# A change to a kernel

A Trainium2 kernel in raw Bass. Each change is traced through the code before it is run; then its result is given, and at the end why.

## The inputs

The reference program's inputs, by name, type and shape:

~~~text
x: float32 [64, 32, 512]
itok_Bx16_0_63: int32 [64, 16]
itok_B_207_1644: int32 [64]
itok_B_0_7: int32 [64]
itok_B_0_23: int32 [64]
itok_B_4_50: int32 [64]
L0_cond_Wq: float32 [4096, 512]
L0_cond_Wk: float32 [1024, 512]
L0_cond_Wv: float32 [1024, 512]
L0_cond_Wo: float32 [512, 4096]
L0_cond_q_norm_w: float32 [128]
L0_cond_k_norm_w: float32 [128]
L0_cond_k_cache: float32 [64, 32, 8, 128]
L0_cond_v_cache: float32 [64, 32, 8, 128]
L1_cond_W: float32 [512, 512]
L1_cond_Wr: float32 [8, 512]
L1_cond_A: float32 [8, 16, 512]
L1_cond_B: float32 [8, 512, 16]
L2_cond_W: float32 [512, 512]
L2_cond_b: float32 [512]
L2_cond_lora_As: float32 [32, 512, 16]
L2_cond_lora_Bs: float32 [32, 16, 512]
L3_cond_A: float32 [64, 512, 16]
L3_cond_B: float32 [64, 16, 512]
~~~

## The kernel

This version passes the check below. Parts that the changes do not touch are left out, as marked.

~~~python
from contextlib import ExitStack
import numpy as np
import concourse.bass as bass
from concourse import mybir
from concourse.alu_op_type import AluOpType as ALU
ACT = mybir.ActivationFunctionType
AX = mybir.AxisListType
F32 = mybir.dt.float32
F32R = mybir.dt.float32r
I32 = mybir.dt.int32
U32 = mybir.dt.uint32
P = 128
B, S, D = 64, 32, 512
DC = D // P
TOK = B * S
TB = P // S
NT = TOK // P
HQ, HK, HD = 32, 8, 128
REP = HQ // HK
NPP, PSIZE, PAGES = 16, 32, 64
L = NPP * PSIZE
KEYS = L + S
KC = L // P
ROWS = REP * S
QUARTER = 4
SLICE = 512
NQ, NK, NV = HQ * HD // SLICE, HK * HD // SLICE, HK * HD // SLICE
NSL = NQ + NK + NV
HS = SLICE // HD
SLOTS = NPP + 2
O_BYTES = 2 * HK * ROWS * 4
WO_EARLY = 24
HI_EARLY = 20
SPLIT_FROM = 6
HALF = HD // 2
# ... lines 36 to 43 left out
ER = E * R1
LOWS = TB * R2
CH = 8
# ... lines 47 to 51 left out
def at_least(engine, sem, value):
    if not (isinstance(value, int) and value <= 0):
        engine.wait_ge(sem, value)
# ... lines 55 to 58 left out
def decoder(nc, x_t, x_rows, w_qkv, wo_t, q_norm_w, k_norm_w, inv_freq, k_pages, v_rows, block_table, seqlens,
            lang, slot2, slot3, w1_t, wr_a_t, b1_rows, w2_t, bias2, a2_rows, b2_rows, b3_rows, a3_rows, out):
    with ExitStack() as whole:
        def sem(name):
            return whole.enter_context(nc.semaphore(name))
        ident = whole.enter_context(nc.sbuf_tensor("ident", [P, P], F32))
        wo_start = nc.sbuf_base
        wo_early = whole.enter_context(nc.sbuf_tensor("wo_early", [P, WO_EARLY, D], F32))
# ... lines 67 to 71 left out
        q_dram = nc.dram_tensor("q_spill", (B, HD, HQ * S), F32, kind="Internal").ap()
        k_dram = nc.dram_tensor("k_spill", (B, HD, HK * S), F32, kind="Internal").ap()
        v_dram = nc.dram_tensor("v_spill", (TOK, HK * HD), F32, kind="Internal").ap()
        o_dram = nc.dram_tensor("o_spill", (B, HD, HQ * S), F32, kind="Internal").ap()
        with nc.Block() as block, ExitStack() as ctx:
            def sb(name, shape, dt=F32):
                return ctx.enter_context(nc.sbuf_tensor(name, shape, dt))
# ... lines 79 to 94 left out
            def load_keys(sp, b, par):
                sp.dma_start(k_t[:, par, NPP].rearrange("p g n -> p (g n)"),
                             k_dram[bass.ds(b, 1)].rearrange("b d n -> (b d) n")).then_inc(qk_in[par], 16)
# ... lines 98 to 100 left out
                for i in range(NPP):
                    sp.dma_start(k_t[:, par, i].rearrange("p g n -> p (g n)"),
                                 k_pages[bass.ds(page[i], 1)].rearrange("b d n -> (b d) n")).then_inc(qk_in[par], 16)
            def load_queries(sp, b, par):
                sp.dma_start(q_t[:, par].rearrange("p g n -> p (g n)"),
                             q_dram[bass.ds(b, 1)].rearrange("b d n -> (b d) n")).then_inc(qk_in[par], 16)
            def name_values(b, par):
                nc.gpsimd.tensor_add(v_row[:, par], page_row[:, bass.ds(b * KC, KC)],
                                     in_page_i[:, :].broadcast_to([P, KC])).then_inc(v_named, 1)
            def gather_values(pool, par, c):
                pool.indirect_dma_start(
                    out=v_c[:, par, c], out_offset=None, in_=v_rows[:, :],
                    in_offset=bass.IndirectOffsetOnAxis(ap=v_row[:, par, c:c + 1], axis=0)).then_inc(v_in[par], 16)
            raw = nc.alloc_sbuf_tensor_at("raw", [P, 2, TB * CH * S], F32, offset=q_start)
            place = [k_start]
            def after(name, shape, halves=""):
                at, n = place[0], int(np.prod(shape[1:])) * 4
# ... lines 118 to 139 left out
            def load_chunk(sp, t, c):
                src = o_dram[bass.ds(t * TB, TB), :, c * CH * S:(c + 1) * CH * S]
# ... lines 142 to 148 left out
            def split_lower(dve, t, c):
                dve.wait_ge(o_hi_done, t * NCH + c + 1)
                nc.vector.tensor_tensor(o_lo[:, c % 2].rearrange("p h (b s) -> p b h s", s=S),
                                        raw[:, c % 2].rearrange("p (b h s) -> p b h s", b=TB, s=S),
                                        o_hi[:, c % 2].bitcast(F32).rearrange("p h (b s) -> p b h s", s=S),
                                        ALU.subtract).then_inc(o_split, 1)
            def load_x(sp, t):
                sp.dma_start(x1[:, :], x_rows[bass.ds(t * P, P), :]).then_inc(x_rows_in, 16)
# ... lines 157 to 168 left out
            projected, copied = project(nc, block, sem, ident, *tables, q_t, k_t, v_c, v_named, wo_early, wo_start, stored, loads, x_t, w_qkv, q_norm_w, k_norm_w,
                    inv_freq, block_table, seqlens, q_dram, k_dram, v_dram)
            own_summed = attend(nc, block, sem, projected, copied, ident, *tables, q_t, k_t, v_c, qk_in, v_in, v_named, wo_early, wo_in, lo_early, hi_early,
# ... lines 172 to 175 left out
            finish(nc, block, sem, own_summed, ident, wo_early, wo_in, lo_early, hi_early, early_split, o_stored, buffers, q_start, early_bytes,
                   raw_in, x_rows_in, w_small_in, load_chunk, load_x, load_weights, split_upper, split_lower, lang, slot2, slot3, a2_rows, b2_rows, b3_rows, a3_rows, out)
def project(nc, block, sem, ident, seq_f, pages, page_row, in_page_i, key_index, q_t, k_t, v_c, v_named, wo_early, wo_start, stored, loads,
# ... lines 179 to 181 left out
    KIND = ["q" if i < NQ else "k" if i < NQ + NK else "v" for i in ORDER]
    TILES = NSL * NT
    GROUPS = NT // QUARTER
    QKS = (NQ + NK) * NT
    assert KIND[0] == KIND[-1] == "v" and "v" not in KIND[1:-1]
    with ExitStack() as ctx:
        def sb(name, shape, dt=F32):
            return ctx.enter_context(nc.sbuf_tensor(name, shape, dt))
# ... lines 190 to 224 left out
        normed = sb("normed", [P, 2, HS, HD])
# ... lines 226 to 231 left out
        flip = [ctx.enter_context(nc.psum_tensor(f"flip{i}", [P, SLICE], F32)) for i in range(2)]
# ... lines 233 to 291 left out
        def _(sp):
# ... lines 293 to 307 left out
            def first_batch(par):
                if par == 0:
                    for i in range(2):
                        sp.wait_ge(stored[i], 16 * (NSL - 1) * GROUPS // 2)
# ... lines 312 to 314 left out
                    split_wait(sp, NSL - 1)
# ... lines 316 to 321 left out
            def store(s, g):
                buf, i = stage[:, g % 2], ORDER[s]
                last = (s * GROUPS + g + 1) * QUARTER
                if KIND[s] == "v":
                    sp.wait_ge(staged_v, v_before(last))
                    at = (i - NQ - NK) * SLICE
# ... lines 328 to 330 left out
                else:
                    sp.wait_ge(staged_qk, qk_before(last))
                    to, at = (q_dram, i * HS * S) if KIND[s] == "q" else (k_dram, (i - NQ) * HS * S)
                    dst = to[g * QUARTER * TB:(g + 1) * QUARTER * TB, :, at:at + HS * S]
                    sp.dma_start(dst.rearrange("b d n -> d b n"),
                                 buf.rearrange("p (b n) -> p b n", n=HS * S)).then_inc(stored[g % 2], 16)
            for s in range(NSL):
                follow_weights(s)
                for g in range(GROUPS):
                    store(s, g)
                    if s == NSL - 1 and g < 2:
                        first_batch(g)
        @block.gpsimd
        def _(pool):
            nc.gpsimd.memset(ident[:, :], 0.0).then_inc(ident_done, 1)
            pool.wait_ge(ident_done, 1)
            nc.gpsimd.affine_select(out=ident[:, :], in_=ident[:, :], compare_op=ALU.not_equal, fill=1.0,
# ... lines 348 to 353 left out
            nc.gpsimd.iota(key_i[:, :], [[1, L]], base=0, channel_multiplier=0).then_inc(iota_done, 1)
# ... lines 355 to 359 left out
            def split(s, c):
                par = s % 2
                if c == 0:
                    w_landed(pool, s)
                    at_least(pool, mm_done, NT * (s - 1))
# ... lines 365 to 368 left out
            def table(to, trig, w, done):
                nc.gpsimd.tensor_mul(to, trig[:, :, :], w.unsqueeze(1).broadcast_to([P, NT, HALF])).then_inc(done, 1)
            def key_table(k):
# ... lines 372 to 375 left out
                to, trig, w = ((straight["k"][:, :, 0:HALF], cos, norm_k[:, 0:HALF]),
                               (cos, cos, norm_k[:, HALF:HD]),
                               (crossed["k"][:, :, 0:HALF], sin, minus_norm[:, 1]),
                               (sin, sin, norm_k[:, 0:HALF]))[k]
                table(to, trig, w, tables_k)
# ... lines 381 to 386 left out
            table(crossed["q"][:, :, HALF:HD], sin, norm_q[:, 0:HALF], crossed_q_done)
# ... lines 388 to 390 left out
            def cross(n):
# ... lines 392 to 395 left out
                at_least(pool, roped_done, m - 1)
                cr = crossed[kind(n)]
                for lo, hi in ((0, HALF), (HALF, 0)):
                    last = nc.gpsimd.tensor_mul(
                        part_c[:, i, :, lo:lo + HALF], normed[:, i, :, hi:hi + HALF],
                        cr[:, t, lo:lo + HALF].unsqueeze(1).broadcast_to([P, HS, HALF]))
                last.then_inc(crossed_done, 1)
            for n in range(NT, TILES + 2):
# ... lines 404 to 406 left out
                if t in (3, 6, 9, 12) and s < NSL:
                    split(s, t // 3 - 1)
            pool.wait_ge(roped_done, QKS)
            for i in range(2):
                pool.wait_ge(stored[i], 16 * (NSL - 1) * GROUPS // 2)
# ... lines 412 to 414 left out
            for par in range(2):
                for c in range(KC):
                    gather_values(pool, par, c)
        @block.scalar
        def _(act):
            def upper(k):
# ... lines 421 to 425 left out
                nc.scalar.activation(x_hi[:, :, cols], x_raw[:, q % 2, :, raw], ACT.Copy).then_inc(x_hi_done, 1)
# ... lines 427 to 429 left out
            def wait_stage(n):
                if n % QUARTER == 0:
                    g = group_of(n)
                    at_least(act, stored[g % 2], 16 * (g // 2))
# ... lines 434 to 436 left out
            def stage_turned(n):
                act.wait_ge(flipped, qk_before(n) + 1)
                wait_stage(n)
                nc.scalar.activation(stage_of(n).rearrange("p (b h s) -> p b h s", h=HS, s=S),
                                     flip[n % 2][:, :].rearrange("p (h b s) -> p b h s", h=HS, s=S), ACT.Copy)\
                    .then_inc(staged_qk, 1)
            def stage_values(n):
                act.wait_ge(mm_done, n + 1)
                wait_stage(n)
                nc.scalar.activation(stage_of(n), acc_of(n)[:, :], ACT.Copy).then_inc(staged_v, 1)
            def drain(n):
                m, i = qk_before(n), n % 2
                act.wait_ge(summed, m + 1)
                nc.scalar.activation(rms[:, i], sumsq[:, i], ACT.Sqrt, bias=eps[:, 0:1], scale=1.0 / HD)\
                    .then_inc(rooted, 1)
                act.wait_ge(rstd_done, m + 1)
                at_least(act, roped_done, m - 1)
                for h in range(HS):
                    last = nc.scalar.activation(normed[:, i, h], acc_of(n)[:, h * HD:(h + 1) * HD], ACT.Copy,
                                                scale=rstd[:, i, h:h + 1])
                last.then_inc(drained, 1)
            def square(n):
                act.wait_ge(mm_done, n + 1)
                nc.scalar.activation(squares[:, n % 2], acc_of(n)[:, :].rearrange("p (h d) -> p h d", d=HD),
                                     ACT.Square).then_inc(squared, 1)
            upper(0)
            for c in range(DC):
                act.wait_ge(w_first[c], 16)
                nc.scalar.activation(w_hi[:, 0, c], w_raw[:, 0, c], ACT.Copy).then_inc(w_hi_done, 1)
# ... lines 466 to 481 left out
        def _(dve):
# ... lines 483 to 487 left out
            def lower(k):
                cols, q, raw = piece(k)
                dve.wait_ge(x_hi_done, k + 1)
                nc.vector.tensor_tensor(x_lo[:, :, cols], x_raw[:, q % 2, :, raw], x_hi[:, :, cols].bitcast(F32),
                                        ALU.subtract).then_inc(x_split, 1)
            nc.vector.memset(eps[:, :], RMS_EPS)
            lower(0)
            for c in (0, 2):
                dve.wait_ge(w_hi_done, c + 1)
                nc.vector.tensor_tensor(w_lo[:, 0, c], w_raw[:, 0, c], w_hi[:, 0, c].bitcast(F32), ALU.subtract)\
# ... lines 498 to 504 left out
            for i in range(TB):
                q = slice(PSIZE * i, PSIZE * (i + 1))
                last = nc.vector.tensor_scalar(pos[q, :], seq_f[q, i::TB], in_page[q, 0:1], None, ALU.add)
            link(last)
            link(nc.vector.tensor_tensor(angle, pos.unsqueeze(2).broadcast_to([P, NT, HALF]),
                                         freq.unsqueeze(1).broadcast_to([P, NT, HALF]), ALU.mult))
            link(nc.vector.tensor_scalar(turns, angle, 1.0 / TWO_PI, ROUND, ALU.mult, ALU.add))
            lower(4)
            link(nc.vector.tensor_scalar(turns, turns, ROUND, None, ALU.subtract))
            link(nc.vector.scalar_tensor_tensor(out=reduced, in0=turns, scalar=-TWO_PI_HI, in1=angle,
                                                op0=ALU.mult, op1=ALU.add))
            link(nc.vector.scalar_tensor_tensor(out=reduced, in0=turns, scalar=-TWO_PI_LO, in1=reduced,
                                                op0=ALU.mult, op1=ALU.add))
# ... lines 518 to 520 left out
            link(nc.vector.tensor_scalar(turns, reduced, TWO_PI / 4, -TWO_PI, ALU.is_gt, ALU.mult))
# ... lines 522 to 525 left out
            for i, norm in enumerate((norm_q, norm_k)):
                nc.vector.tensor_scalar(minus_norm[:, i], norm[:, HALF:HD], -1.0, None, ALU.mult).then_inc(minus_done, 1)
            for i in range(TB):
                q = slice(PSIZE * i, PSIZE * (i + 1))
                nc.vector.tensor_scalar(page_row[q, :].rearrange("p (b c) -> p b c", c=KC),
                                        pages[q, :].rearrange("p (b c i) -> p b c i", c=KC, i=TB)[:, :, :, i],
                                        float(PSIZE), None, ALU.mult)
# ... lines 533 to 535 left out
            for half in (slice(0, HALF), slice(HALF, HD)):
                nc.vector.tensor_tensor(straight["q"][:, :, half], cos, norm_q[:, half].unsqueeze(1).broadcast_to([P, NT, HALF]),
                                        ALU.mult).then_inc(straight_q_done, 1)
            dve.wait_ge(straight_q_done, 2)
            def go_straight(n):
# ... lines 541 to 543 left out
                at_least(dve, roped_done, m)
                dve.wait_ge(drained, m + 1)
                nc.vector.tensor_tensor(part_s[:, :, :], normed[:, i],
                                        straight[kind(n)][:, t].unsqueeze(1).broadcast_to([P, HS, HD]),
                                        ALU.mult).then_inc(straight_done, 1)
# ... lines 549 to 552 left out
            def add(n):
# ... lines 554 to 556 left out
                at_least(dve, flipped, m - 1)
# ... lines 558 to 572 left out
        def _(pe):
            pe.wait_ge(ident_done, 2)
            def first_tile():
                toks, bank = slice(0, P), acc_of(0)[:, :]
                pe.wait_ge(x_hi_done, 1)
                for c in range(DC):
                    pe.wait_ge(w_hi_done, c + 1)
                    pe.matmul(bank, x_hi[:, c, toks], w_hi[:, 0, c], start=c == 0, stop=False)
                pe.wait_ge(x_split, 1)
                for c in range(DC):
                    pe.matmul(bank, x_lo[:, c, toks], w_hi[:, 0, c], start=False, stop=False)
                pe.wait_ge(first_split, DC)
                for c in range(DC):
                    last = pe.matmul(bank, x_hi[:, c, toks], w_lo[:, 0, c], start=False, stop=c == DC - 1)
                last.then_inc(mm_done, 1)
            def multiply(n):
# ... lines 589 to 597 left out
                bank, toks = acc_of(n)[:, :], slice(t * P, (t + 1) * P)
                for c in range(DC):
                    pe.matmul(bank, x_hi[:, c, toks], w_hi[:, s % 2, c], start=c == 0, stop=False)
                    pe.matmul(bank, x_hi[:, c, toks], w_lo[:, s % 2, c], start=False, stop=False)
                    last = pe.matmul(bank, x_lo[:, c, toks], w_hi[:, s % 2, c], start=False, stop=c == DC - 1)
                last.then_inc(mm_done, 1)
            def turn(n):
                m, i = qk_before(n), n % 2
                pe.wait_ge(roped_done, m + 1)
                at_least(pe, staged_qk, m - 1)
                for h in range(HS):
                    last = pe.transpose(flip[i][:, h * P:(h + 1) * P], roped[:, i, h], ident[:, :])
                last.then_inc(flipped, 1)
            first_tile()
            for n in range(1, TILES):
                multiply(n)
                if is_qk(n - 3):
                    turn(n - 3)
        return mm_done, staged_v
def attend(nc, block, sem, projected, copied, ident, seq_f, pages, page_row, in_page_i, key_index, q_t, k_t, v_c, qk_in, v_in, v_named, wo_early,
           wo_in, lo_early, hi_early, hi_early_done, early_split, stored, o_stored, loads, load_chunk, load_first, load_late, split_upper,
           split_lower, wo_t, v_dram, o_dram):
    UNITS = 2 * HK
    PAIRS = B // 2
    BANK = 512
    CUT = 9
    LOW = 2
    QUAD = P // S
# ... lines 626 to 644 stand in the diff
        pt_a = [ps(f"pt_a{i}", [P, BANK]) for i in range(2)]
# ... lines 646 to 657 stand in the diff
        masked_in = sem("mask_built")
        masked = sem("masked")
        weighed = sem("weighed")
        inverted = sem("inverted")
        normed = sem("weights_normed")
        turned = sem("weights_turned")
        pt_a_out = sem("pt_a_out")
        pt_b_out = sem("pt_b_out")
        summed = sem("values_summed")
        own_summed = sem("own_values_summed")
        o_out = sem("o_out")
        QK_DMAS = 2 + NPP
        WO_WITH = [range(0, 0), range(0, 2 * HS, HS), range(2 * HS, 4 * HS, HS), range(4 * HS, WO_EARLY, HS)]
        def over_pairs(engine, emit, tail):
            for p in range(PAIRS):
                emit(p, p == 0)
            tail(PAIRS)
# ... lines 675 to 685 stand in the diff
                             o_t[:, par].rearrange("p g n -> p (g n)")).then_inc(o_stored[par], 16)
            def emit(p):
# ... lines 688 to 710 stand in the diff
            for par in range(2):
                sp.wait_ge(o_stored[par], 16 * TB // 2)
            for c in range(2):
                load_chunk(sp, 0, c)
            store(B - 2, 0)
            load_first(sp)
            sp.wait_ge(summed, (B - 1) * HK)
            store(B - 1, 1)
# ... lines 719 to 726 stand in the diff
                pool.wait_ge(hi_early_done, h + 1)
                nc.gpsimd.tensor_sub(lo_early[:, h], wo_early[:, h], hi_early[:, h].bitcast(F32)).then_inc(early_split, 1)
            def emit(p):
                for par in range(2):
                    b = p * 2 + par
                    pool.wait_ge(summed, (b - 1) * HK)
                    name_values(b, par)
                    pool.wait_ge(v_named, b + 1)
                    for c in range(KC):
                        at_least(pool, summed, (b - 1) * HK + c)
                        gather_values(pool, par, c)
                    if SPLIT_FROM <= b < SPLIT_FROM + HI_EARLY:
                        split_weights(b - SPLIT_FROM)
            for p in range(1, PAIRS):
                emit(p)
        @block.scalar
        def _(act):
# ... lines 744 to 757 stand in the diff
                                     o_banks[quad % 2][:, :], ACT.Copy).then_inc(o_out, 1)
# ... lines 759 to 764 stand in the diff
                        o_evacuate(n // QUAD - 2)
                    act.wait_ge(masked, n + 1)
                    nc.scalar.activation(probs[:, j % SLOTS_P], probs[:, j % SLOTS_P], ACT.Exp, scale=-1.0,
                                         bias=neg_max[:, j % 2:j % 2 + 1],
                                         accum_out=row_sum[:, j % 2:j % 2 + 1]).then_inc(weighed, 1)
            def tail(p):
                n = p * UNITS
                pt_evacuate(n - 3, (n - 3) % 2)
                o_evacuate(n // QUAD - 2)
# ... lines 774 to 777 left out
                o_evacuate(n // QUAD - 1)
            over_pairs(act, emit, tail)
        @block.vector
        def _(dve):
            def pt_evacuate(n, i):
                dve.wait_ge(turned, n + 1)
                at_least(dve, summed, n - 1)
                nc.vector.tensor_copy(p_t[:, i, 0:LOW].rearrange("p c n -> p (c n)"), pt_a[i][:, 0:LOW * ROWS])\
                    .then_inc(pt_a_out, 1)
# ... lines 787 to 798 stand in the diff
                    nc.vector.memset(mask[:, :, L:KEYS], 0.0).then_inc(own_unmasked, 1)
                    dve.wait_ge(own_unmasked, 1)
                for j in range(UNITS):
                    n = p * UNITS + j
                    par, g, i = j // HK, j % HK, j % 2
                    if g == 0:
                        b = p * 2 + par
                        nc.vector.tensor_scalar(mask[:, par, 0:L], key_index[:, :], seq_f[:, bass.ds(b, 1)], NEG,
                                                ALU.is_ge, ALU.mult).then_inc(masked_in, 1)
                        dve.wait_ge(masked_in, b + 1)
                    at_least(dve, turned, n - SLOTS_P + 1)
                    dve.wait_ge(scored, n + 1)
                    nc.vector.tensor_tensor_reduce(out=probs[:, j % SLOTS_P], in0=s_run, in1=mask[:, par], scale=-SCALE,
                                                   scalar=3.0e38, op0=ALU.add, op1=ALU.min,
                                                   accum_out=neg_max[:, i:i + 1]).then_inc(masked, 1)
                    if n >= LAG:
                        pt_evacuate(n - LAG, (n - LAG) % 2)
# ... lines 816 to 828 stand in the diff
                    split_lower(dve, 0, c)
            over_pairs(dve, emit, tail)
        @block.tensor
        def _(pe):
            def score(n, p, j):
                par, g = j // HK, j % HK
                if g == 0:
                    pe.wait_ge(qk_in[par], 16 * QK_DMAS * (p + 1))
                at_least(pe, masked, n)
                if n == 0:
                    pe.wait_ge(copied, NV * NT - 2)
                for columns, slots in ((slice(BANK - CUT * PSIZE, BANK), slice(0, CUT)),
                                       (slice(BANK, BANK - CUT * PSIZE + KEYS), slice(CUT, NPP + 1))):
                    last = pe.matmul(s_bank[:, columns].rearrange("p (s t) -> p s t", t=PSIZE), q_t[:, par, g],
                                     k_t[:, par, slots, g], start=True, stop=True)
                last.then_inc(scored, 1)
            def weigh_values(n):
                par, g, i = n // HK % 2, n % HK, n % 2
                if g == 0:
                    pe.wait_ge(v_in[par], 16 * KC * (n // UNITS + 1))
                if n % QUAD == 0:
                    at_least(pe, o_out, n // QUAD - 1)
                pe.wait_ge(pt_a_out, n + 1)
                for c in range(KC):
                    if c == LOW:
                        pe.wait_ge(pt_b_out, n + 1)
                    last = pe.matmul(o_of(n), v_c[:, par, c, g * HD:(g + 1) * HD], p_t[:, i, c], start=n % QUAD == 0 and c == 0, stop=False)
                last.then_inc(summed, 1)
# ... lines 857 to 904 stand in the diff
           raw_in, x_rows_in, w_small_in, load_chunk, load_x, load_weights, split_upper, split_lower, lang, slot2, slot3, a2_rows, b2_rows, b3_rows, a3_rows, out):
    GATE_STEPS = 10
    assert R2 == R3
    with ExitStack() as ctx:
        def sb(name, shape, dt=F32):
            return ctx.enter_context(nc.sbuf_tensor(name, shape, dt))
        def ps(name, shape):
            return ctx.enter_context(nc.psum_tensor(name, shape, F32))
        raw, wo_late, lo_late, w1, w1_lo, o_hi, o_lo, o_split, wr_a, b1, b1_lo, bias, x1, up2, up2_lo, down2 = buffers
# ... lines 914 to 926 left out
        low = sb("low", [P, ER])
# ... lines 928 to 958 left out
        turn = ps("turn", [P, D])
# ... lines 960 to 983 left out
        def of_heads(early, late, h0, h1):
            return early[:, h0:h1] if h1 <= WO_EARLY else late[:, h0 - WO_EARLY:h1 - WO_EARLY]
# ... lines 986 to 996 left out
        def _(sp):
            def follow_chunk(t, c):
                at_least(sp, o_split, t * NCH + c - 1)
                load_chunk(sp, t, c)
            def gather(t, i, wait):
                rows_d, rows_u = (a2_rows, b3_rows)[i], (b2_rows, a3_rows)[i]
                down, up = (down2, down3)[i], ups[i][0]
                _, slot = nc.values_load_multi_w_load_instructions(
                    slots[0:1, bass.ds(t, 1), i].rearrange("o t a -> o (t a)"), engines=[mybir.EngineType.SP],
# ... lines 1006 to 1008 left out
                for a in range(TB):
                    sp.dma_start(down[:, a].rearrange("p c r -> p (c r)"),
                                 rows_d[bass.ds(slot[a], 1)].rearrange("s p n -> (s p) n")).then_inc(down_in[i], 16)
                    for first in (0, LOWS):
                        sp.dma_start(up[first + R2 * a:first + R2 * (a + 1), :],
                                     rows_u[bass.ds(slot[a], 1)].rearrange("s r n -> (s r) n")).then_inc(up_in[i], 16)
            def store(t):
                sp.wait_ge(x4_done, t + 1)
                sp.dma_start(out[bass.ds(t * P, P), :], x[:, :]).then_inc(out_stored, 16)
# ... lines 1018 to 1026 left out
            for par in range(2):
                sp.wait_ge(o_stored[par], 16 * (B // 2))
            for c in range(NCH - 1):
                follow_chunk(1, c)
            def follow(t, ahead):
                follow_chunk(t + 1, NCH - 1)
                if ahead:
# ... lines 1034 to 1036 left out
                if ahead:
                    follow_chunk(t + 2, 1)
                gather(t + 1, 0, True)
                if ahead:
                    follow_chunk(t + 2, 2)
                store(t)
                gather(t + 1, 1, True)
            with sp.Fori(0, NT - 2) as t:
                follow(t, True)
            follow(NT - 2, False)
            store(NT - 1)
# ... lines 1048 to 1054 stand in the diff
            pool.wait_ge(own_set, 2)
            for own, scale in ((own2, LORA_SCALING), (own3, 1.0)):
                for a in range(TB):
                    nc.gpsimd.memset(own[S * a:S * (a + 1), a, :], scale).then_inc(own_set, 1)
            pool.wait_ge(own_set, 2 + 2 * TB)
            for k in POOL_PIECES:
                pool.wait_ge(wo_hi_done, k - FIRST_PIECE + 1)
                low_half, whole_piece, high_half = wo_lower(k)
                nc.gpsimd.tensor_sub(low_half, whole_piece, high_half).then_inc(wo_split_pool, 1)
# ... lines 1064 to 1077 left out
            with pool.Fori(0, NT) as t:
# ... lines 1079 to 1082 left out
        def _(act):
            def upper(t, c):
                at_least(act, chunk_done, t * NCH + c - 1)
                split_upper(act, t, c)
            def x_turn_out(t, layer):
                act.wait_ge(x_turned, t * LAYERS + layer + 1)
                nc.scalar.activation(x_t[:, :, :].rearrange("p c n -> p (c n)"), turn[:, :], ACT.Copy).then_inc(xt_out, 1)
                if layer < 2:
                    nc.scalar.activation(xt_hi[:, :, :].rearrange("p c n -> p (c n)"), turn[:, :], ACT.Copy).then_inc(xt_hi_done, 1)
            def low_turn_out(t, layer):
                n = 2 * low_width(layer)
                act.wait_ge(low_turned, t * LAYERS + layer + 1)
                nc.scalar.activation(low_t[:, :, :].rearrange("p i n -> p (i n)")[:, 0:n], turn[:, 0:n], ACT.Copy)\
                    .then_inc(low_out, 1)
            def upper_up(t, i):
                up, up_hi, _ = ups[i]
                act.wait_ge(up_in[i], (t + 1) * 16 * 2 * TB)
                nc.scalar.activation(up_hi[:, :], up[:, :], ACT.Copy).then_inc(up_hi_done[i], 1)
            def chain(t, ahead, beyond):
# ... lines 1102 to 1107 left out
                if ahead:
                    upper(t + 1, 2)
                x_turn_out(t, 1)
                if ahead:
# ... lines 1112 to 1120 left out
            for k in PIECES:
# ... lines 1122 to 1124 left out
                nc.scalar.activation(hi_late[:, h0:h0 + WO_PIECE], wo_raw(k), ACT.Copy).then_inc(wo_hi_done, 1)
# ... lines 1126 to 1128 left out
            for par in range(2):
                act.wait_ge(o_stored[par], 16 * (B // 2))
            nc.scalar.activation(w1_hi[:, :, :], w1[:, :, :], ACT.Copy).then_inc(w_hi_done, 1)
            nc.scalar.activation(b1_hi[:, :], b1[:, :], ACT.Copy).then_inc(w_hi_done, 1)
            nc.scalar.activation(w2_hi[:, :, :], w2[:, :, :], ACT.Copy).then_inc(w_hi_done, 1)
            upper(1, 0)
            upper(1, 1)
            with act.Fori(0, NT - 2) as t:
# ... lines 1137 to 1140 left out
        def _(dve):
            def lower(t, c):
                split_lower(dve, t, c)
            def lower_x(t, layer):
                dve.wait_ge(xt_hi_done, t * 2 + layer + 1)
                nc.vector.tensor_tensor(xt_lo[:, :, :], x_t[:, :, :], xt_hi[:, :, :].bitcast(F32), ALU.subtract)\
                    .then_inc(xt_lo_done, 1)
            def halve_low(t, layer):
# ... lines 1149 to 1152 left out
                nc.vector.tensor_tensor(low_halves[:, n:2 * n], low[:, 0:n], low_halves[:, 0:n].bitcast(F32), ALU.subtract)\
# ... lines 1154 to 1157 left out
            def chain(t, par, before, ahead, beyond):
# ... lines 1159 to 1170 left out
                if ahead:
                    lower(t + 1, 1)
                link(nc.vector.tensor_scalar(lang_bias[:, :], expert[:, :], lang_f[:, bass.ds(t, 1)], LANG_BIAS,
                                             ALU.is_equal, ALU.mult))
# ... lines 1175 to 1178 left out
                nc.vector.tensor_tensor(gap[:, :], top[:, 1:2], highest[:, :], ALU.subtract).then_inc(gap_done, 1)
# ... lines 1180 to 1183 left out
                link(nc.vector.tensor_scalar(denom[:, :], ratio[:, :], 1.0, 1.0 / MOE_SCALING, ALU.add, ALU.mult))
                link(nc.vector.reciprocal(gate[:, 0:1], denom[:, :]))
                link(nc.vector.tensor_tensor(gate[:, 1:2], gate[:, 0:1], ratio[:, :], ALU.mult))
                link(nc.vector.tensor_scalar(gates1[:, :], expert[:, :], top_f[:, 0:1], gate[:, 0:1], ALU.is_equal, ALU.mult))
                link(nc.vector.tensor_scalar(gates[:, :], expert[:, :], top_f[:, 1:2], gate[:, 1:2], ALU.is_equal, ALU.mult))
# ... lines 1189 to 1191 left out
                nc.vector.tensor_tensor(low[:, :].rearrange("p (e r) -> p e r", r=R1),
                                        slim[:, E:E + ER].rearrange("p (e r) -> p e r", r=R1),
                                        gates[:, :].unsqueeze(2).broadcast_to([P, E, R1]), ALU.mult).then_inc(low_step, 1)
                halve_low(t, 0)
                if ahead:
                    lower(t + 1, 2)
                dve.wait_ge(wide_done, t * LAYERS + 1)
                at_least(dve, out_stored, t * 16)
# ... lines 1200 to 1202 left out
                nc.vector.tensor_tensor(low[:, 0:LOWS], slim[:, 0:LOWS], own2[:, :, :].rearrange("p a r -> p (a r)"),
                                        ALU.mult).then_inc(low_step, 1)
                halve_low(t, 1)
                if ahead:
# ... lines 1207 to 1213 left out
                nc.vector.tensor_tensor(low[:, 0:LOWS], slim[:, 0:LOWS], own3[:, :, :].rearrange("p a r -> p (a r)"),
                                        ALU.mult).then_inc(low_step, 1)
                halve_low(t, 2)
            for k in PIECES:
                if k in DVE_PIECES:
                    dve.wait_ge(wo_hi_done, k - FIRST_PIECE + 1)
                    low_half, whole_piece, high_half = wo_lower(k)
                    nc.vector.tensor_tensor(low_half, whole_piece, high_half, ALU.subtract).then_inc(wo_split, 1)
# ... lines 1222 to 1229 left out
            for par in range(2):
                dve.wait_ge(o_stored[par], 16 * (B // 2))
            chain(0, 0, False, True, True)
            with dve.Fori(0, (NT - 4) // 2) as p:
# ... lines 1234 to 1239 left out
        HEAD_START = 4
        @block.tensor
        def _(pe):
            def heads(t, par, h0, h1):
                for h in range(h0, h1):
# ... lines 1245 to 1261 left out
                    last = pe.matmul(projs[par][:, :], o_lo[:, c % 2, i], upper, start=False, stop=h == HQ - 1)
                    if i == CH - 1:
                        last.then_inc(chunk_done, 1)
            def chain(t, par, ahead, beyond):
                at = [HEAD_START]
                def fill(n):
                    for h in range(at[0], at[0] + n):
                        if h < HQ and ahead:
# ... lines 1270 to 1272 left out
                    at[0] += n
                for layer, (residual, done) in enumerate(((x1, x1_done), (x, x2_done), (x, x3_done))):
                    pe.wait_ge(done, t + 1)
                    for c in range(DC):
                        last = pe.transpose(turn[:, c * P:(c + 1) * P], residual[:, c * P:(c + 1) * P], ident[:, :])
                    last.then_inc(x_turned, 1)
# ... lines 1279 to 1282 left out
                    for c in range(DC):
                        if layer == 0:
                            last = pe.matmul(slim[:, 0:E + ER], x_t[:, c], wr_a[:, c], start=c == 0, stop=c == DC - 1)
                        else:
                            last = pe.matmul(slim[:, 0:LOWS], x_t[:, c], (down2, down3)[layer - 1][:, :, c, :],
                                             start=c == 0, stop=c == DC - 1)
                    last.then_inc(slim_done, 1)
                    if layer < 2:
                        w_hi, w_lo = ((w1_hi, w1_lo), (w2_hi, w2_lo))[layer]
                        if layer == 0:
                            at_least(pe, x4_done, t)
# ... lines 1294 to 1305 left out
                    for i in range(2 * low_width(layer) // P):
                        last = pe.transpose(turn[:, i * P:(i + 1) * P], low_halves[:, i * P:(i + 1) * P].bitcast(F32), ident[:, :])
                    last.then_inc(low_turned, 1)
                    fill((3, 3, 4)[layer])
                    pe.wait_ge(low_out, t * LAYERS + layer + 1)
                    if layer == 0:
# ... lines 1312 to 1315 left out
                        last = pe.matmul(wide[:, :], low_t[:, 1], b1_hi[:, :], start=False, stop=True)
                    else:
# ... lines 1318 to 1320 left out
                        last = pe.matmul(wide[:, :], low_t[:, 0], up_lo[:, :], start=False, stop=True)
                    last.then_inc(wide_done, 1)
                    fill((2, 2, 0)[layer])
                assert at[0] == HQ + HEAD_START
# ... lines 1325 to 1328 left out
            with pe.Fori(0, (NT - 4) // 2) as p:
# ... lines 1330 to 1334 left out
def kernel(**inputs):
# ... lines 1336 to 1343 left out
    exponent = np.arange(0, HD, 2, dtype=np.float32) / np.float32(HD)
    arrays = {
        "x_t": chunked(x).reshape(P, DC, 4, TOK // 4).transpose(2, 0, 1, 3),
        "x_rows": x,
        "w_qkv": chunked(w).reshape(P, DC, NSL, SLICE).transpose(2, 0, 1, 3),
# ... lines 1349 to 1377 left out
~~~

## The check

Each version is built for the chip and then run in the instruction-level simulator with its race detector on. The run must end, and the outputs must be finite and agree with the reference within bounds. A version can fail by a data race, a semaphore race, a deadlock, NaN or inf, wrong values, a read of memory that it has not written, or a refusal by the build. The simulator fills memory that was never written with NaN and refuses most reads of bytes that still belong to an earlier tile. The race detector takes semaphore waits and drains, with what follows from them, as order. Queue order serves between TensorE's matmuls and transposes, except in the row-tile case below; on another engine it does not order a compute instruction's write after an earlier compute instruction's read, whatever the distance. It also counts as data races, when nothing orders them, two engines on one PSUM bank and 32-partition quadrant, reads included; two matmuls from different row tiles of one tiling mode into one bank and quadrant; and two Pool instructions in which different Q7 cores both read or both write the same 16 partitions, the cores being counted from each operand's start partition. A wait on an engine's compute instruction covers its earlier compute instructions. Most reads of SBUF or PSUM bytes last written under another tensor's name are refused, padding included.

## Change 1, to the kernel above

~~~diff
--- before.py
+++ after.py
@@ -626,19 +626,22 @@
     QUADS = HK // QUAD
     SLOTS_P = QUAD
     LAG = 3
+    FIRST_VALUES, VALUES_AT = 2, 5
     with ExitStack() as ctx:
         def sb(name, shape, dt=F32):
             return ctx.enter_context(nc.sbuf_tensor(name, shape, dt))
         def ps(name, shape):
             return ctx.enter_context(nc.psum_tensor(name, shape, F32))
-        v_own = sb("v_own", [P, 2, HK * HD])
+        v_raw = sb("v_raw", [S, 2, HK * HD])
+        v_own = sb("v_own", [P, 2, HK * HD], F32R)
         mask = sb("mask", [P, 2, KEYS])
         probs = sb("probs", [P, SLOTS_P, KEYS])
-        own = sb("own", [P, 2, QUAD, S])
+        own = sb("own", [P, SLOTS_P, QUAD, S], F32R)
         neg_max = sb("neg_max", [P, 2])
         row_sum = sb("row_sum", [P, 2])
         inv_sum = sb("inv_sum", [P, 2])
-        p_t = sb("p_t", [P, 2, KC + 1, ROWS])
+        p_t = sb("p_t", [P, 2, KC, ROWS])
+        own_t = sb("own_t", [P, 2, ROWS], F32R)
         o_t = nc.alloc_sbuf_tensor_at("o_t", [P, 2, HK, ROWS], F32, offset=o_start(nc))
         s_bank = ps("s_bank", [P, 2 * BANK])
         s_run = s_bank[:, BANK - CUT * PSIZE:BANK - CUT * PSIZE + KEYS]
@@ -646,12 +649,14 @@
         pt_b = [ps(f"pt_b{i}", [P, BANK]) for i in range(2)]
         o_banks = [ps(f"o_bank{i}", [P, BANK]) for i in range(2)]
         def own_of(n):
-            return own[:, n // QUAD % 2].rearrange("p u s -> p (u s)")
+            return own[:, n % SLOTS_P].rearrange("p k s -> p (k s)").bitcast(F32)
         def is_last(n):
             return n % QUAD == QUAD - 1
         assert nc.sbuf_base <= hi_start(nc)
         load_keys, load_queries, name_values, gather_values = loads
-        v_own_in = [sem("v_own_in0"), sem("v_own_in1")]
+        v_raw_in = [sem("v_raw_in0"), sem("v_raw_in1")]
+        v_hi_done, v_lo_done = sem("v_hi_done"), sem("v_lo_done")
+        own_hi_done, own_out = sem("own_hi_done"), sem("own_weights_out")
         own_cleared = sem("own_cleared")
         own_unmasked = sem("own_unmasked")
         scored = sem("scored")
@@ -675,11 +680,9 @@
         @block.sync
         def _(sp):
             def load_v_own(b, par):
-                at_least(sp, own_summed, (b - 1) * QUADS)
-                for a in range(QUAD):
-                    to = v_own[a * S:(a + 1) * S, par].rearrange("p (q a d) -> p q a d", a=QUAD, d=HD)[:, :, a]
-                    src = v_dram[bass.ds(b * S, S), :].rearrange("s (q a d) -> s q a d", a=QUAD, d=HD)[:, :, a]
-                    sp.dma_start(to, src).then_inc(v_own_in[par], 16)
+                at_least(sp, v_lo_done, b - 1)
+                at_least(sp, v_hi_done, 2 * (b - 1))
+                sp.dma_start(v_raw[:, par], v_dram[bass.ds(b * S, S), :]).then_inc(v_raw_in[par], 16)
             def store(b, par):
                 sp.wait_ge(o_out, b * QUADS + QUADS)
                 sp.dma_start(o_dram[bass.ds(b, 1)].rearrange("b d n -> (b d) n"),
@@ -688,23 +691,28 @@
                 for par in range(2):
                     b = p * 2 + par
                     early = isinstance(b, int)
+                    first = early and b < len(WO_WITH)
                     if not (early and b < 2):
                         sp.wait_ge(scored, (b - 1) * HK)
                         load_keys(sp, b, par)
                         load_queries(sp, b, par)
-                    load_v_own(b, par)
-                    if early:
+                    if early and b == 0:
+                        load_v_own(b, par)
+                    if not (early and b == B - 1):
+                        load_v_own(b + 1, 1 - par)
+                    if first:
                         for h in WO_WITH[b]:
                             sp.dma_start(wo_early[:, h:h + HS], wo_t[:, h:h + HS, :]).then_inc(wo_in, 16)
                     if not (early and b < 2):
                         store(b - 2, par)
             for i in range(2):
                 sp.wait_ge(stored[i], 16 * NSL * (NT // QUARTER) // 2)
-            sp.wait_ge(own_cleared, 2)
+            sp.wait_ge(projected, NSL * NT)
             emit(0)
             emit(1)
-            with sp.Fori(2, PAIRS) as p:
+            with sp.Fori(2, PAIRS - 1) as p:
                 emit(p)
+            emit(PAIRS - 1)
             sp.wait_ge(scored, (B - 1) * HK)
             load_late(sp)
             sp.wait_ge(scored, B * HK)
@@ -719,8 +727,8 @@
         @block.gpsimd
         def _(pool):
             pool.wait_ge(projected, NSL * NT)
-            for par in range(2):
-                nc.gpsimd.memset(v_own[:, par], 0.0).then_inc(own_cleared, 1)
+            nc.gpsimd.memset(v_own[3 * S:4 * S, :, :], 0.0).then_inc(own_cleared, 1)
+            nc.gpsimd.memset(own[:, :, 3], 0.0).then_inc(own_cleared, 1)
             def split_weights(h):
                 pool.wait_ge(wo_in, 16 * (WO_EARLY // HS))
                 nc.gpsimd.tensor_copy(hi_early[:, h], wo_early[:, h]).then_inc(hi_early_done, 1)
@@ -744,14 +752,21 @@
             def pt_evacuate(n, i):
                 act.wait_ge(turned, n + 1)
                 at_least(act, summed, n - 1)
-                upto = KC + 1 if is_last(n) else KC
-                if is_last(n):
-                    at_least(act, own_summed, n // QUAD)
-                nc.scalar.activation(p_t[:, i, LOW:upto].rearrange("p c n -> p (c n)"), pt_b[i][:, 0:(upto - LOW) * ROWS],
+                nc.scalar.activation(p_t[:, i, LOW:KC].rearrange("p c n -> p (c n)"), pt_b[i][:, 0:(KC - LOW) * ROWS],
                                      ACT.Copy).then_inc(pt_b_out, 1)
+                at_least(act, own_summed, n - 1)
+                nc.scalar.activation(own_t[:, i], pt_b[i][:, (KC - LOW) * ROWS:(KC - LOW + 1) * ROWS], ACT.Copy)\
+                    .then_inc(own_out, 1)
+            def upper_values(b):
+                act.wait_ge(v_raw_in[b % 2], 16 * (b // 2 + 1))
+                at_least(act, own_summed, (b - 1) * HK)
+                if b < 2:
+                    act.wait_ge(projected, NSL * NT)
+                for k in range(2):
+                    nc.scalar.activation(v_own[k * S:(k + 1) * S, b % 2], v_raw[:, b % 2], ACT.Copy).then_inc(v_hi_done, 1)
             def o_evacuate(quad):
                 b, q = quad // QUADS, quad % QUADS
-                act.wait_ge(own_summed, quad + 1)
+                act.wait_ge(own_summed, (quad + 1) * QUAD)
                 if q == 0:
                     at_least(act, o_stored[b % 2], b // 2 * 16)
                 nc.scalar.activation(o_t[:, b % 2, q * QUAD:(q + 1) * QUAD].rearrange("p g n -> p (g n)"),
@@ -759,6 +774,10 @@
             def emit(p, first):
                 for j in range(UNITS):
                     n = p * UNITS + j
+                    if n == FIRST_VALUES:
+                        upper_values(0)
+                    if n % HK == VALUES_AT and n // HK + 1 < B:
+                        upper_values(n // HK + 1)
                     if n >= LAG:
                         pt_evacuate(n - LAG, (n - LAG) % 2)
                     if n >= 2 * QUAD and n % QUAD == 0:
@@ -787,12 +806,19 @@
             def invert(n, i):
                 dve.wait_ge(weighed, n + 1)
                 nc.vector.reciprocal(inv_sum[:, i:i + 1], row_sum[:, i:i + 1]).then_inc(inverted, 1)
-            def normalise(j):
+            def normalise(n, j):
                 inverse = inv_sum[:, j % 2:j % 2 + 1]
-                nc.vector.tensor_scalar(own[:, j // QUAD % 2, j % QUAD], probs[:, j % SLOTS_P, L:KEYS], inverse, None, ALU.mult)\
+                i, of_own = j % SLOTS_P, probs[:, j % SLOTS_P, L:KEYS]
+                nc.vector.tensor_scalar(own[:, i, 0:3:2], of_own.unsqueeze(1).broadcast_to([P, 2, S]), inverse, None, ALU.mult)\
+                    .then_inc(own_hi_done, 1)
+                nc.vector.tensor_scalar(probs[:, i, 0:L], probs[:, i, 0:L], inverse, None, ALU.mult).then_inc(normed, 1)
+                dve.wait_ge(own_hi_done, n + 1)
+                nc.vector.scalar_tensor_tensor(own[:, i, 1], of_own, inverse, own[:, i, 0].bitcast(F32), ALU.mult, ALU.subtract)\
                     .then_inc(normed, 1)
-                nc.vector.tensor_scalar(probs[:, j % SLOTS_P, 0:L], probs[:, j % SLOTS_P, 0:L], inverse, None, ALU.mult)\
-                    .then_inc(normed, 1)
+            def lower_values(b):
+                dve.wait_ge(v_hi_done, 2 * b + 2)
+                nc.vector.tensor_tensor(v_own[2 * S:3 * S, b % 2], v_raw[:, b % 2], v_own[0:S, b % 2].bitcast(F32), ALU.subtract)\
+                    .then_inc(v_lo_done, 1)
             def emit(p, first):
                 if first:
                     dve.wait_ge(projected, NSL * NT)
@@ -816,13 +842,17 @@
                     if n >= 1:
                         invert(n - 1, 1 - i)
                         dve.wait_ge(inverted, n)
-                        normalise((j - 1) % UNITS)
+                        normalise(n - 1, (j - 1) % UNITS)
+                    if n == FIRST_VALUES:
+                        lower_values(0)
+                    if n % HK == VALUES_AT + 1 and n // HK + 1 < B:
+                        lower_values(n // HK + 1)
             def tail(p):
                 n = p * UNITS
                 pt_evacuate(n - 3, (n - 3) % 2)
                 invert(n - 1, 1)
                 dve.wait_ge(inverted, n)
-                normalise(UNITS - 1)
+                normalise(n - 1, UNITS - 1)
                 for m in (n - 2, n - 1):
                     pt_evacuate(m, m % 2)
                 for c in range(2):
@@ -857,48 +887,44 @@
             def o_of(n):
                 at = n % QUAD * ROWS
                 return o_banks[n // QUAD % 2][:, at:at + ROWS]
-            def weigh_own(quad):
-                par = quad // QUADS % 2
-                if quad % QUADS == 0:
-                    pe.wait_ge(v_own_in[par], 16 * QUAD * (quad // (2 * QUADS) + 1))
-                for n in range(quad * QUAD, quad * QUAD + QUAD):
-                    g = n % HK
-                    last = pe.matmul(o_of(n), v_own[:, par, g * HD:(g + 1) * HD], p_t[:, 1, KC], start=False, stop=is_last(n))
-                last.then_inc(own_summed, 1)
+            def weigh_own(n):
+                b, g = n // HK, n % HK
+                if g == 0:
+                    pe.wait_ge(v_hi_done, 2 * b + 2)
+                    pe.wait_ge(v_lo_done, b + 1)
+                pe.wait_ge(own_out, n + 1)
+                pe.matmul(o_of(n), v_own[:, b % 2, g * HD:(g + 1) * HD], own_t[:, n % 2], start=False, stop=is_last(n))\
+                    .then_inc(own_summed, 1)
             def turn(n):
                 i = n % 2
                 at_least(pe, pt_a_out, n - 1)
                 at_least(pe, pt_b_out, n - 1)
+                at_least(pe, own_out, n - 1)
                 if n == 0:
                     pe.wait_ge(copied, NV * NT)
+                    pe.wait_ge(own_cleared, 2)
                 pe.wait_ge(normed, 2 * n + 2)
                 for c in range(KC):
                     bank, at = (pt_a, c) if c < LOW else (pt_b, c - LOW)
-                    last = pe.transpose(bank[i][:, at * ROWS:(at + 1) * ROWS],
-                                        probs[:, n % SLOTS_P, c * P:(c + 1) * P], ident[:, :])
-                if is_last(n):
-                    at = KC - LOW
-                    last = pe.transpose(pt_b[i][:, at * ROWS:(at + 1) * ROWS], own_of(n), ident[:, :])
-                last.then_inc(turned, 1)
+                    pe.transpose(bank[i][:, at * ROWS:(at + 1) * ROWS], probs[:, n % SLOTS_P, c * P:(c + 1) * P], ident[:, :])
+                at = KC - LOW
+                pe.transpose(pt_b[i][:, at * ROWS:(at + 1) * ROWS], own_of(n), ident[:, :]).then_inc(turned, 1)
             def emit(p, first):
                 for j in range(UNITS):
                     n = p * UNITS + j
                     score(n, p, j)
                     if n >= LAG + 1:
                         weigh_values(n - LAG - 1)
-                        if is_last(n - LAG - 1):
-                            weigh_own((n - LAG - 1) // QUAD)
+                        weigh_own(n - LAG - 1)
                     if n >= 2:
                         turn(n - 2)
             def tail(p):
                 n = p * UNITS
-                weigh_values(n - 4)
-                turn(n - 2)
-                weigh_values(n - 3)
-                turn(n - 1)
-                weigh_values(n - 2)
-                weigh_values(n - 1)
-                weigh_own(n // QUAD - 1)
+                for m, ahead in ((n - 4, n - 2), (n - 3, n - 1), (n - 2, None), (n - 1, None)):
+                    weigh_values(m)
+                    weigh_own(m)
+                    if ahead is not None:
+                        turn(ahead)
             over_pairs(pe, emit, tail)
         return own_summed
 def finish(nc, block, sem, own_summed, ident, wo_early, wo_in, lo_early, hi_early, early_split, o_stored, buffers, early_start, early_bytes,
@@ -1048,7 +1074,7 @@
             sp.wait_ge(out_stored, 16 * NT)
         @block.gpsimd
         def _(pool):
-            pool.wait_ge(own_summed, 2 * B)
+            pool.wait_ge(own_summed, HK * B)
             nc.gpsimd.iota(expert_i[:, :], [[1, E]], base=0, channel_multiplier=0).then_inc(expert_set, 1)
             for own in (own2, own3):
                 nc.gpsimd.memset(own[:, :, :], 0.0).then_inc(own_set, 1)
~~~

### Trace

1. The hunks, in order.
- Allocations: new `v_raw` [32, 2, 1024]. `v_own` becomes F32R, `own` becomes [128, 4, 4, 32] F32R, `p_t` loses a chunk, and `own_t` [128, 2, 128] F32R is new.
- `own_of`, and new semaphores `v_raw_in`, `v_hi_done`, `v_lo_done`, `own_hi_done`, `own_out`.
- SP: one DMA per batch into `v_raw`, one batch ahead; the start waits for `projected`; the last pair is peeled.
- Pool: two memsets, of `v_own[3*S:4*S]` and of `own[:, :, 3]`.
- ACT: `pt_evacuate` also fills `own_t`; `upper_values`; the `o_evacuate` count.
- DVE: `normalise` makes high and low parts; `lower_values`.
- PE: `weigh_own(n)` and an own transpose for every unit.
- `finish`: `own_summed` now counts to `HK * B`.

2. Allocations. Per partition, `v_raw` adds 8192 bytes, `own` goes from 1024 to 2048, `p_t` loses 1024 and `own_t` adds 1024. The growth is 9216 bytes. The limit `assert nc.sbuf_base <= hi_start(nc)` depends on lines left out, so no total can be formed.

3. Arithmetic. Rows of `v_own`: 0-31 high, 32-63 high, 64-95 low, 96-127 zero. Blocks of `own`: `own[:, i, 0:3:2]` writes the high part to 0 and 2, `own[:, i, 1]` gets the low part, and 3 is zero. After the transpose the 128 rows pair as high·high, high·low, low·high, zero·zero. That is the three-term product. Both matmul operands are F32R, and both are written as F32R by their producers.

4. Accumulation. Does `start=False` in `weigh_own(n)` meet a valid bank? `weigh_values(n)` comes directly before it on PE, and it starts the bank with `n % QUAD == 0 and c == 0`. Later units find clear bits in their own columns and overwrite them, then `weigh_own` adds. By the Trainium skill's PSUM page, one `first_mm` per bank with disjoint columns is sound. This closes.

5. SP loads. b=0 loads batches 0 and 1 with nonpositive waits. b=1 loads batch 2 into half 0 after `v_lo_done` 1 and `v_hi_done` 2, which are the readers of batch 0. A middle b=20 loads 21 after `v_lo_done` 20 and `v_hi_done` 40, which cover batch 19. b=63 loads nothing. `v_raw_in[par]` reaches 16*(b//2+1), and a second load on that parity follows the readers of the first, so increments do not mix.

6. Deadlock. ACT at n=2 runs `upper_values(0)` before its exp; DVE at n=2 runs `lower_values(0)` after its TTR of unit 2; PE needs both at `weigh_own(0)`, in its trip 4. At n=13 `upper_values(2)` needs `own_summed` 8, from `weigh_own(7)` in PE trip 11, which needs scores only through 11. `pt_evacuate(n-3)` in ACT trip n needs `own_summed` n-4, from PE trip n-1. SP at b waits for `lower_values(b-1)`, done in batch b-2 at unit 6. In the tail PE orders own n-4, turn n-2, own n-3, turn n-1, own n-2, own n-1; ACT and DVE evacuations follow from those. No cycle appears.

7. Reuse of `own` and `own_t`. In trip n DVE waits `turned` n-3, and the increment now sits on the own transpose, so slot n-4 is free before `normalise(n)` one trip later. `normed` reaches 2n+2, and the second increment is on the low-part write, itself behind `own_hi_done` n+1. `own_t[:, i]` is rewritten after `own_summed` n-1, covering unit n-2. PE rewrites `pt_b` after `own_out` n-1. `inv_sum[i]` is rewritten at `invert(n+2)` after `weighed` n+3, which follows `masked` n+3, a DVE instruction later than the low-part read. All close.

8. `v_own` rows 0-95. ACT waits `own_summed` (b-1)*8 before writing batch b, covering b-2; DVE follows ACT through `v_hi_done`. Its two SBUF inputs, `v_raw[:, b % 2]` and `v_own[0:S, ...]`, both start at partition 0. This closes on the wait and on the shared quadrant.

9. Pool memsets. The code now has
`nc.gpsimd.memset(v_own[3 * S:4 * S, :, :], 0.0).then_inc(own_cleared, 1)`
`nc.gpsimd.memset(own[:, :, 3], 0.0).then_inc(own_cleared, 1)`.
The check counts Q7 cores from each operand's start partition. The first operand starts at partition 96 and spans 32, so core 0 writes 96-111 and core 1 writes 112-127. The second starts at 0 and spans 128, so core 6 writes 96-111 and core 7 writes 112-127. Different cores write the same two groups of 16 partitions.

10. Does anything order the two? No wait stands between them. `pool.wait_ge(projected, NSL * NT)` is before both, and PE's `pe.wait_ge(own_cleared, 2)` orders only later readers. The Trainium skill's GPSIMD page states that consecutive Pool instructions are no barrier between Q7 cores. The bytes are different, but the check's rule names partitions, and it includes two reads, which no byte conflict could explain.

11. A comparison inside the kernel: `finish` memsets `own[S * a:S * (a + 1), a, :]` in quadrants and then has `pool.wait_ge(own_set, 2 + 2 * TB)` before `tensor_sub` on the unrelated `wo` pieces. That wait is just what separates quadrant writes from full-width writes under the partition rule. The removed memsets of `v_own[:, par]` both started at partition 0 with 128 rows, so each partition kept its core. Only the new pair mixes them.

12. Later Pool work: `name_values` at p=1, b=2 waits `summed` 8, which comes after `turn(0)` and its `own_cleared` wait, so it is ordered. In `finish`, `HK * B` = 512 equals one increment per unit over 64 batches.

13. Weighing. The remaining rings, counts and operands close. The adjacent memsets put partitions 96-127 under cores 0-1 and then 6-7 with no wait, on every schedule. The forecast is a data race reported between them. The remaining doubts are whether the detector asks for overlapping bytes, and the space assertion, whose limit is left out.

Verdict before the run: it fails with a data race (chance of passing: 20 in 100).

### Result

The version was refused by the build.

~~~text
AssertionError: memset: ap has dtype dt.float32r, which MEMSET cannot write (the compiler back end fails NEFF generation with NCC_IXCG864, an ISA check); memset a float32 bitcast of the access pattern instead, ap.bitcast(dt.float32), which fills it with the constant's float32 bits (a float32r matmul truncates the low 12 mantissa bits of whatever the tile holds)
  line 1401, in kernel: decoder(nc, *args, out)
  line 171, in decoder: own_summed = attend(nc, block, sem, projected, copied, ident, *tables, q_t, k_t, v_c, qk_in, v_in, v_named, wo_early, wo_in, lo_early, hi_early,
  line 727, in attend: @block.gpsimd
  line 730, in _: nc.gpsimd.memset(v_own[3 * S:4 * S, :, :], 0.0).then_inc(own_cleared, 1)
~~~

## Trying a fix

The message says that MEMSET cannot write float32r and names line 730, `nc.gpsimd.memset(v_own[3 * S:4 * S, :, :], 0.0)`. The change gave `v_own` the dtype F32R but left its memset on the plain slice. The next line, the memset of `own[:, :, 3]`, has the same slip, since `own` is F32R too. Both can take a float32 bitcast; going back to F32 for `v_own` would lose an F32R matmul operand. The refusal stopped the build before steps 9 and 10 could be tested: the first memset puts partitions 96-127 under cores 0 and 1, the second under cores 6 and 7, and nothing orders them. A wait on `own_cleared` at 1 between them supplies the order. PE's later wait for 2 still counts both.

~~~diff
--- before.py
+++ after.py
@@ -728,6 +728,7 @@
         def _(pool):
             pool.wait_ge(projected, NSL * NT)
-            nc.gpsimd.memset(v_own[3 * S:4 * S, :, :], 0.0).then_inc(own_cleared, 1)
-            nc.gpsimd.memset(own[:, :, 3], 0.0).then_inc(own_cleared, 1)
+            nc.gpsimd.memset(v_own[3 * S:4 * S, :, :].bitcast(F32), 0.0).then_inc(own_cleared, 1)
+            pool.wait_ge(own_cleared, 1)
+            nc.gpsimd.memset(own[:, :, 3].bitcast(F32), 0.0).then_inc(own_cleared, 1)
             def split_weights(h):
                 pool.wait_ge(wo_in, 16 * (WO_EARLY // HS))
~~~

The bitcasts keep shape, address and the zero bits, and give MEMSET a dtype it can write. The wait closes the core overlap and cannot deadlock, because the first memset depends only on `projected`. The space assertion stands before the Pool block, so the build already passed it. The remaining risk is a fault that the refusal hid, likely reuse of projection memory at the shifted addresses, whose layout is left out, or a dtype rule elsewhere. Chance of passing: 77 in 100.

The patched version passed the check.

The run confirms that the patched version builds and passes; it was not run on a chip. The bitcasts cure the refusal, which needs nothing else. The wait on `own_cleared` answers the trace's separate race; no run had the bitcasts without it, so its need is not proven by a run. It gives up the overlap of the two memsets across the Q7 cores.

## Why change 1 failed

The rule that decides the case, that MEMSET cannot write float32r, comes from the message alone. It concerns the dtype of the operand, so no order of waits could have met it.

In the old kernel `v_own` and `own` were declared without a dtype, so `sb` gave them F32, and the memset of `v_own[:, par]` was legal. `own` had no memset at all.

On a chip. The build refuses this version, so no program exists and nothing reaches a chip.

The trace in hindsight. Step 3 went wrong: "Both matmul operands are F32R, and both are written as F32R by their producers." The dtype was treated as a matter for matmul only, and the memsets were never asked whether they may write it. Step 9 quoted both memsets and checked only their partitions. Step 13's "The remaining rings, counts and operands close" was false for the two memset operands, and its forecast named a data race where the build refused. Step 1 had recorded `v_own` and `own` as F32R.

Whether memset takes that dtype is not printed before the message. The diff itself bitcasts other uses: `own_of` ends in `.bitcast(F32)`, and the low-part subtractions read `own[:, i, 0].bitcast(F32)` and `v_own[0:S, b % 2].bitcast(F32)`. Those are reads; the ACT and DVE writes of these tensors keep F32R. The two memsets were the Pool writes of them, with no bitcast.

The core count in steps 9 and 10 follows the check's stated rule. The patched version puts a wait between the memsets, so it does not have that hazard; no run here shows the race reported. Step 5's waits for the `v_raw` loads stand unchanged in the patched version, which passed. The space assertion, left open in steps 2 and 13, holds: it stands before the Pool block in which the build stopped.

To carry over. When a change redeclares a tensor as float32r, check every instruction that writes it for whether it may write that dtype; a memset may not, and the message gives a float32 bitcast as the cure. Do this before tracing order, since a refusal by the build comes before any race.
